# A change to a kernel

A Trainium2 kernel in raw Bass for eight cores. Each change is traced through the code before it is run; then its result is given, and at the end why.

## The inputs

From the reference program:

~~~python
kernel_name = 'mk_prb_d1_jaxref_1024_ee5abd'
def setup_inputs(seed: int = 0):
    np.random.seed(seed)
    _w = jnp.asarray
    def _L0_attn_setup():
        import jax, jax.numpy as jnp
        import numpy as np
        E = 1024
        H = 16
        D = E // H
        K = 17
        SCALE = D ** (-0.5)
        MAX_DIST = float(K // 2)
        MASK_PENALTY = 10000.0
        def _ln(x, g, b, eps=1e-05):
            mu = jnp.mean(x, axis=-1, keepdims=True)
            var = jnp.mean(jnp.square(x - mu), axis=-1, keepdims=True)
            return (x - mu) * jax.lax.rsqrt(var + eps) * g + b
        key = jax.random.key(seed)
        ks = jax.random.split(key, 6)
        def s(k, shape, std):
            return jax.random.normal(k, shape, jnp.float32) * std
        return {'x': jax.random.normal(ks[0], (4, 2048, E), jnp.float32), 'Wq': s(ks[1], (E, E), E ** (-0.5)), 'Wkv': s(ks[2], (E, 2 * E), E ** (-0.5)), 'q_g': jnp.ones((D,), jnp.float32), 'q_b': jnp.zeros((D,), jnp.float32), 'k_g': jnp.ones((D,), jnp.float32), 'k_b': jnp.zeros((D,), jnp.float32), 'Wwin': s(ks[3], (E, 2 * H), 0.1 * E ** (-0.5)), 'bwin': jnp.zeros((2 * H,), jnp.float32), 'Wout': s(ks[4], (E, E), E ** (-0.5))}
    _L0_attn_in = _L0_attn_setup()
    def _L0_ffn_setup():
        import jax, jax.numpy as jnp
        import numpy as np
        MANT_BITS = 8
        _PWL_X = jnp.linspace(-4.0, 4.0, 33, dtype=jnp.float32)
        _PWL_Y = 0.5 * _PWL_X * (1.0 + jax.lax.erf(_PWL_X / jnp.sqrt(jnp.float32(2.0))))
        def float2fix(x, mantissa_bits):
            s = jnp.float32(2.0 ** mantissa_bits)
            q = jnp.round(x * s) / s
            return x + jax.lax.stop_gradient(q - x)
        def pwlin_gelu_basic(x, mantissa_bits_in, mantissa_bits_out):
            xq = float2fix(x, mantissa_bits_in)
            y = jnp.interp(xq, _PWL_X, _PWL_Y)
            y = jnp.where(xq > 4.0, xq, jnp.where(xq < -4.0, jnp.float32(0.0), y))
            return float2fix(y, mantissa_bits_out)
        key = jax.random.key(seed)
        k_x, k_w1, k_b1, k_w2, k_b2 = jax.random.split(key, 5)
        dim, ff_dim = (1024, 4096)
        B, S = (32, 512)
        sc1 = 1.0 / np.sqrt(dim)
        sc2 = 1.0 / np.sqrt(ff_dim)
        return {'x': jax.random.normal(k_x, (B, S, dim), dtype=jnp.float32), 'w1': jax.random.uniform(k_w1, (dim, ff_dim), jnp.float32, -sc1, sc1), 'b1': jax.random.uniform(k_b1, (ff_dim,), jnp.float32, -sc1, sc1), 'w2': jax.random.uniform(k_w2, (ff_dim, dim), jnp.float32, -sc2, sc2), 'b2': jax.random.uniform(k_b2, (dim,), jnp.float32, -sc2, sc2)}
    _L0_ffn_in = _L0_ffn_setup()
    _d = {
        "L0_attn_x": _L0_attn_in["x"],
        "L0_attn_Wq": _L0_attn_in["Wq"],
        "L0_attn_Wkv": _L0_attn_in["Wkv"],
        "L0_attn_q_g": _L0_attn_in["q_g"],
        "L0_attn_q_b": _L0_attn_in["q_b"],
        "L0_attn_k_g": _L0_attn_in["k_g"],
        "L0_attn_k_b": _L0_attn_in["k_b"],
        "L0_attn_Wwin": _L0_attn_in["Wwin"],
        "L0_attn_bwin": _L0_attn_in["bwin"],
        "L0_attn_Wout": _L0_attn_in["Wout"],
        "L0_ffn_w1": _L0_ffn_in["w1"],
        "L0_ffn_b1": _L0_ffn_in["b1"],
        "L0_ffn_w2": _L0_ffn_in["w2"],
        "L0_ffn_b2": _L0_ffn_in["b2"],
    }
    _x0 = _d["L0_attn_x"]
    _d["L0_attn_x"] = jax.random.normal(jax.random.fold_in(jax.random.key(seed), 1), (4, 4096, 1024), dtype=_x0.dtype)
    del _x0
    return _d
~~~

## The kernel

This version passes the check below. Parts that the changes do not touch are left out, as marked.

~~~python
import numpy as np
import ml_dtypes
from contextlib import ExitStack
import concourse.bass as bass
import concourse.mybir as mybir
from concourse.bass_utils import run_bass_kernel_spmd
# ... lines 7 to 12 stand in the diff
B, L, E = 4, 4096, 1024
H, D = 16, 64
F = 4096
T = 2048
NT = 16
EC = 8
# ... lines 19 to 24 stand in the diff
    def __init__(self, sem):
        self.sem, self.n = sem, 0
    def step(self, ins):
        ins.then_inc(self.sem, 1)
        self.n += 1
    def join(self, eng):
        eng.wait_ge(self.sem, self.n)
def build_nc():
    nc = bass.Bass("TRN2", target_bir_lowering=False)
    xm = nc.dram_tensor("xm", [T, E], F32, kind="ExternalInput").ap()
    xh = nc.dram_tensor("xh", [16, E], F32, kind="ExternalInput").ap()
    mskin = nc.dram_tensor("mskin", [128, 16], F32, kind="ExternalInput").ap()
    Wq = nc.dram_tensor("Wq", [E, E], F32, kind="ExternalInput").ap()
    Wkv = nc.dram_tensor("Wkv", [E, 2 * E], F32, kind="ExternalInput").ap()
    Wwin = nc.dram_tensor("Wwin", [E, 2 * H], F32, kind="ExternalInput").ap()
    Wout = nc.dram_tensor("Wout", [E, E], F32, kind="ExternalInput").ap()
    w1 = nc.dram_tensor("w1", [E, F], F32, kind="ExternalInput").ap()
    w2 = nc.dram_tensor("w2", [F, E], F32, kind="ExternalInput").ap()
    qg2 = nc.dram_tensor("qg2", [128, 1], F32, kind="ExternalInput").ap()
    qb2 = nc.dram_tensor("qb2", [128, 1], F32, kind="ExternalInput").ap()
    kg2 = nc.dram_tensor("kg2", [128, 1], F32, kind="ExternalInput").ap()
    kb2 = nc.dram_tensor("kb2", [128, 1], F32, kind="ExternalInput").ap()
    b1c = nc.dram_tensor("b1c", [128, FC], F32, kind="ExternalInput").ap()
    bwin1 = nc.dram_tensor("bwin1", [128, 2 * H], F32, kind="ExternalInput").ap()
    b2r = nc.dram_tensor("b2r", [128, E], F32, kind="ExternalInput").ap()
# ... lines 50 to 55 stand in the diff
    Rmc = nc.inline_tensor(np.ascontiguousarray(rmv.astype(ml_dtypes.bfloat16)), name="Rmc").ap()
    c025 = nc.inline_tensor(np.full((128, 1), 0.25, np.float32), name="c025").ap()
# ... lines 58 to 106 stand in the diff
        def xnf(kc, c0, n):
            return g1[:, kc * 2048 + c0: kc * 2048 + c0 + n]
        def vshv(p0, pn, jt, c0, n):
            return g4[p0:p0 + pn, jt * 1024 + c0: jt * 1024 + c0 + n]
        g6w = g6[:].rearrange("p (kc j) -> p kc j", j=1024)
        s_const = sem("s_const")
        s_wq = sem("s_wq")
        s_w12b = sem("s_w12b")
        s_wwin = sem("s_wwin")
# ... lines 116 to 122 stand in the diff
        x_ld = [sem("x_ld0"), sem("x_ld1")]
        x_mv = sem("x_mv")
        x_sd = sem("x_sd")
        x_n = sem("x_n")
# ... lines 127 to 149 left out
        c_pn = sem("c_pn")
        c_ptr = sem("c_ptr")
        c_pt = sem("c_pt")
        c_av = sem("c_av")
# ... lines 154 to 176 stand in the diff
            @blk.sync
            def _(sync):
                for dst, src in ((cR, Rmc), (cI, ident), (c25, c025), (cep, ceps),
                                 (qgs, qg2), (qbs, qb2), (kgs, kg2), (kbs, kb2),
                                 (b1s, b1c), (mskt, mskin), (bwb, bwin1)):
                    sync.dma_start(out=dst[:], in_=src).then_inc(s_const, 16)
                for tt in range(NT):
# ... lines 184 to 186 left out
                    sync.dma_start(out=xr[:, sl * E:(sl + 1) * E],
                                   in_=xm[tt * 128:(tt + 1) * 128, :]).then_inc(x_ld[sl], 16)
                sync.dma_start(out=hx, in_=xh).then_inc(h_ld, 16)
            @blk.gpsimd
            def _(gp):
                gp.dma_start(out=g6w, in_=Wq.rearrange("(kc p) j -> p kc j", p=128)).then_inc(s_wq, 16)
                gp.dma_start(out=w1b, in_=w1).then_inc(s_w12b, 16)
                gp.dma_start(out=w2b, in_=w2).then_inc(s_w12b, 16)
# ... lines 195 to 197 left out
            def _(v):
# ... lines 199 to 202 left out
                for tt in range(NT + 1):
# ... lines 204 to 223 left out
                    v.tensor_scalar(xnt, xt, mv[:, 0:1], rs, ALU.subtract, ALU.mult).then_inc(x_n, 1)
# ... lines 225 to 229 left out
                    else:
                        v.tensor_copy(xnhf[:], PT[:, 1024:1152]).then_inc(x_cp, 1)
            @blk.scalar
            def _(a):
                a.wait_ge(s_const, 16 * NCONST)
                for tt in range(NT + 1):
# ... lines 236 to 238 left out
                    a.activation(stat[0:np_, s0 + 24:s0 + 25], stat[0:np_, s0 + 17:s0 + 18],
                                 AF.Sqrt, bias=cep[0:np_, :], scale=1.0).then_inc(x_sd, 1)
            @blk.tensor
            def _(pe):
                for tt in range(NT + 1):
# ... lines 244 to 247 left out
                    for kc in range(EC):
                        if tt < NT:
                            ins = pe.transpose(PT[:, kc * 128:(kc + 1) * 128],
                                               xnr[:, sl * E + kc * 128: sl * E + (kc + 1) * 128], cI[:])
                        else:
                            ins = pe.transpose(PT[:, 1024 + kc * 16:1024 + (kc + 1) * 16],
                                               hb16[:, kc * 128:(kc + 1) * 128], cI[0:16, 0:16])
                    ins.then_inc(x_tr, 1)
        def head_norm(v, u, src, sq, dst, np_, base):
# ... lines 257 to 267 left out
            v.tensor_tensor(c[1], c[4], c[3], ALU.subtract).then_inc(p_var, 1)
# ... lines 269 to 271 left out
            for h in range(H):
                ins = v.tensor_scalar(dst[:, h * D:(h + 1) * D], src[:, h * D:(h + 1) * D],
                                      c[2][:, h:h + 1], c[3][:, h:h + 1],
                                      ALU.subtract, ALU.mult)
            ins.then_inc(p_n, 1)
        for which in range(2):
            u0 = which * NT
            with nc.Block() as blk:
# ... lines 280 to 285 left out
                def _(pe):
                    pe.wait_ge(s_wq if which == 0 else s_wk, 16)
                    for tt in range(NT + 1):
                        if tt < NT:
# ... lines 290 to 292 left out
                            for kc in range(EC):
                                for s in range(2):
                                    ins = pe.matmul(
# ... lines 296 to 299 left out
                            ins.then_inc(p_mm, 1)
                        if tt >= 1:
# ... lines 302 to 305 left out
                            for kc in range(EC):
                                ins = pe.transpose(
                                    PT[:, kc * 128:(kc + 1) * 128],
                                    xnr[:, (t1 % 2) * E + kc * 128:(t1 % 2) * E + (kc + 1) * 128], cI[:])
                            ins.then_inc(p_tr, 1)
                @blk.scalar
                def _(a):
                    for tt in range(NT):
# ... lines 314 to 317 left out
                        a.activation(sm1[:, 0:E], PA[:, sl * 1024:(sl + 1) * 1024], AF.Silu).then_inc(p_silu, 1)
                        a.wait_ge(p_var, u + 1)
                        base = sl * 96
                        a.activation(st16[:, base + 80:base + 96], st16[:, base + 16:base + 32],
                                     AF.Sqrt, bias=cep[:], scale=1.0).then_inc(p_sd, 1)
                @blk.vector
                def _(v):
                    for tt in range(NT + 1):
# ... lines 326 to 328 left out
                        if tt >= 1:
# ... lines 330 to 339 left out
                            v.tensor_scalar(dst, srcp, gg[:], bb[:], ALU.mult, ALU.add).then_inc(p_cp, 1)
        with nc.Block() as blk:
# ... lines 342 to 346 left out
            def _(pe):
                pe.wait_ge(s_wv, 16)
                for tt in range(NT + 1):
# ... lines 350 to 353 left out
                    for kc in range(EC):
                        for s in range(2):
                            lhs = xnf(kc, tt * 128, 128) if tt < NT else xnhf[:, kc * 16:(kc + 1) * 16]
                            ins = pe.matmul(
# ... lines 358 to 360 left out
                    ins.then_inc(v_mm, 1)
            @blk.scalar
            def _(a):
                for tt in range(NT + 1):
# ... lines 365 to 369 left out
                    a.activation(xnr[0:m, sl * 1024:(sl + 1) * 1024],
                                 PA[0:m, sl * 1024:(sl + 1) * 1024], AF.Silu).then_inc(v_silu, 1)
# ... lines 372 to 385 left out
        with nc.Block() as blk:
# ... lines 387 to 391 left out
            def _(pe):
                pe.wait_ge(s_wk2, 16)
                for kc in range(EC):
                    for s in range(2):
                        ins = pe.matmul(PA[0:16, s * 512:(s + 1) * 512], xnhf[:, kc * 16:(kc + 1) * 16],
                                        g6[:, kc * 1024 + s * 512: kc * 1024 + (s + 1) * 512],
                                        start=(kc == 0), stop=(kc == EC - 1))
                ins.then_inc(p_mm, 1)
                pe.wait_ge(p_n, 33)
                for kc in range(EC):
                    ins = pe.transpose(PT[:, 1024 + kc * 16:1024 + (kc + 1) * 16],
                                       hb16[:, kc * 128:(kc + 1) * 128], cI[0:16, 0:16])
                ins.then_inc(p_tr, 1)
                pe.wait_ge(s_wwin, 16)
                for tt in range(NT):
                    pe.wait_ge(w_in, tt) if tt >= 1 else pe.wait_ge(p_silu, 33)
                    for kc in range(EC):
                        ins = pe.matmul(PA[:, 0:32], xnf(kc, tt * 128, 128), wwinb[:, kc * 32:(kc + 1) * 32],
                                        start=(kc == 0), stop=(kc == EC - 1))
                    ins.then_inc(w_mm, 1)
            @blk.scalar
            def _(a):
                a.wait_ge(p_mm, 33)
                a.activation(hx, PA[0:16, 0:1024], AF.Silu).then_inc(p_silu, 1)
# ... lines 416 to 418 left out
                for tt in range(NT):
# ... lines 420 to 422 left out
                    a.activation(sm1[:, 1024:1056], sm1[:, 1056:1088], AF.Tanh, scale=0.5).then_inc(w_th, 1)
# ... lines 424 to 450 left out
        with nc.Block() as blk:
            @blk.vector
            def _(v):
                nmx, sme, sme2 = stat[:, 0:8], stat[:, 16:24], stat[:, 32:40]
                for n in range(2 * NT):
                    tt, hg = n // 2, n % 2
                    for hh in range(8):
                        h = hg * 8 + hh
                        ins = v.tensor_scalar(Lg[:, hh * WJ:(hh + 1) * WJ], cR[:],
                                              width[:, tt * H + h:tt * H + h + 1],
                                              nshp[:, tt * H + h:tt * H + h + 1], ALU.subtract, ALU.mult)
                    ins.then_inc(c_arg, 1)
                    v.wait_ge(c_tanh, n + 1)
                    for rnd in range(4):
                        v.wait_ge(c_sc, 4 * n + rnd + 1)
                        ins = v.scalar_tensor_tensor(
                            lgv[:, rnd * 2:rnd * 2 + 2, :], sav[:, rnd * 2:rnd * 2 + 2, :], 5e3,
                            PA[:, 0:1024].rearrange("p (k j) -> p k j", j=512)[:, :, 0:WJ], ALU.mult, ALU.add)
                        ins.then_inc(c_lg, 1)
# ... lines 470 to 472 left out
                    v.tensor_tensor(sav, lgv, nmx.unsqueeze(2).broadcast_to([128, 8, WJ]), ALU.add).then_inc(c_sh, 1)
# ... lines 474 to 480 left out
                    v.tensor_tensor(pnb.rearrange("p (h j) -> p h j", j=256)[:, :, 0:WJ], lgv,
                                    sme2.unsqueeze(2).broadcast_to([128, 8, WJ]), ALU.mult).then_inc(c_pn, 1)
# ... lines 483 to 485 left out
                    v.tensor_copy(otmp[:, hg * 512:(hg + 1) * 512],
                                  PA[:, 1024 + hg * 512:1024 + (hg + 1) * 512]).then_inc(c_o, 1)
            @blk.scalar
            def _(a):
                for n in range(2 * NT):
                    tt, hg = n // 2, n % 2
                    a.wait_ge(c_arg, n + 1)
                    a.activation(sarg, Lg, AF.Tanh).then_inc(c_tanh, 1)
                    a.wait_ge(c_sh, n + 1)
                    a.activation(Lg, sarg, AF.Exp).then_inc(c_exp, 1)
                    a.wait_ge(c_ptr, n + 1)
                    if n >= 1:
                        a.wait_ge(c_av, n)
                    a.activation(ptsb, PT[:, 0:2048], AF.Copy).then_inc(c_pt, 1)
                    if hg == 1:
                        a.wait_ge(c_otr, tt + 1)
                        a.activation(g3[:].rearrange("p (kc t) -> p kc t", t=2048)[:, :, tt * 128:(tt + 1) * 128],
                                     PT[:, 0:1024].rearrange("p (kc t) -> p kc t", t=128), AF.Copy
                                     ).then_inc(c_ocp, 1)
            @blk.tensor
            def _(pe):
                for n in range(2 * NT):
                    tt, hg = n // 2, n % 2
                    for rnd in range(4):
                        if 4 * n + rnd >= 1:
                            pe.wait_ge(c_lg, 4 * n + rnd)
                        for k2 in range(2):
                            h = hg * 8 + rnd * 2 + k2
                            kc, p0 = h // 2, (h % 2) * 64
                            ins = pe.matmul(PA[:, k2 * 512:k2 * 512 + WJ],
                                            g2[p0:p0 + 64, kc * 2048 + tt * 128: kc * 2048 + tt * 128 + 128],
                                            g5[p0:p0 + 64, kc * 2064 + tt * 128: kc * 2064 + tt * 128 + WJ],
                                            start=True, stop=True)
                        ins.then_inc(c_sc, 1)
# ... lines 520 to 524 left out
                    for g in range(16):
                        ins = pe.transpose(PT[:, g * 128:(g + 1) * 128], pnb[:, g * 128:(g + 1) * 128], cI[:])
                    ins.then_inc(c_ptr, 1)
# ... lines 528 to 530 left out
                    for hh in range(8):
                        h = hg * 8 + hh
                        o_out = PA[:, 1024 + h * 64:1024 + (h + 1) * 64]
                        pe.matmul(o_out, ptsb[:, (2 * hh) * 128:(2 * hh + 1) * 128],
                                  vshv(0, 128, tt, h * 64, 64), start=True, stop=False)
                        ins = pe.matmul(o_out, ptsb[0:16, (2 * hh + 1) * 128:(2 * hh + 2) * 128],
                                        vshv(0, 16, tt + 1, h * 64, 64), start=False, stop=True)
                    ins.then_inc(c_av, 1)
                    if hg == 1:
                        pe.wait_ge(c_o, n + 1)
# ... lines 541 to 760 stand in the diff
           L0_ffn_w1, L0_ffn_b1, L0_ffn_w2, L0_ffn_b2):
    x = np.ascontiguousarray(np.asarray(L0_attn_x, dtype=np.float32))
    Wqv = np.ascontiguousarray(np.asarray(L0_attn_Wq, dtype=np.float32))
# ... lines 764 to 781 left out
    b2r = np.ascontiguousarray(np.broadcast_to(b2[None, :], (128, E)))
# ... lines 783 to 806 left out
    res = run_bass_kernel_spmd(nc, in_maps, core_ids=list(range(8)))
# ... lines 808 to 812 left out
~~~

## The check

Each version is built for the chip and then run in the instruction-level simulator with its race detector on. The run must end, and the outputs must be finite and agree with the reference within bounds. A version can fail by a data race, a semaphore race, a deadlock, NaN or inf, wrong values, a read of memory that it has not written, or a refusal by the build. The simulator fills memory that was never written with NaN and refuses most reads of bytes that still belong to an earlier tile.

## Change 1, to the kernel above

~~~diff
--- before.py
+++ after.py
@@ -7,6 +7,7 @@
 F32 = mybir.dt.float32
 BF16 = mybir.dt.bfloat16
 I32 = mybir.dt.int32
+I16 = mybir.dt.int16
 AF = mybir.ActivationFunctionType
 ALU = mybir.AluOpType
 AX = mybir.AxisListType
@@ -19,6 +20,7 @@
 FC = 32
 WJ = 144
 SEC = 512
+SB0 = 16512
 NSEC = 4
 _CACHE = {}
 class Raw:
@@ -50,6 +52,7 @@
     out = nc.dram_tensor("out", [T, E], F32, kind="ExternalOutput").ap()
     w1b = nc.dram_tensor("w1b", [E, F], BF16, kind="Internal").ap()
     w2b = nc.dram_tensor("w2b", [F, E], BF16, kind="Internal").ap()
+    res = nc.dram_tensor("res", [T, E], F32, kind="Internal").ap()
     ident = nc.inline_tensor(np.eye(128, dtype=ml_dtypes.bfloat16), name="ident").ap()
     rmv = np.abs(np.arange(WJ, dtype=np.float32)[None, :]
                  - (np.arange(128, dtype=np.float32)[:, None] + 8.0))
@@ -58,49 +61,47 @@
     ceps = nc.inline_tensor(np.full((128, 1), 1e-5, np.float32), name="ceps").ap()
     ctx = ExitStack()
     with ctx:
-        def sb(name, shape, dt):
-            return ctx.enter_context(nc.sbuf_tensor(name, shape, dt))
         def psalloc(name, shape, dt):
             return ctx.enter_context(nc.psum_tensor(name, shape, dt))
         def sem(name):
             return ctx.enter_context(nc.semaphore(name))
-        g1 = sb("g1", [128, 16384], BF16)
-        g2 = sb("g2", [128, 16384], BF16)
-        g3 = sb("g3", [128, 16384], BF16)
-        g4 = sb("g4", [128, 17408], BF16)
-        g5 = sb("g5", [128, 16512], BF16)
-        g6 = sb("g6", [128, 8192], BF16)
-        sm1 = sb("sm1", [128, 2048], F32)
-        cR = sb("cR", [128, WJ], BF16)
-        cI = sb("cI", [128, 128], BF16)
-        c25 = sb("c25", [128, 1], F32)
-        cep = sb("cep", [128, 1], F32)
-        qgs = sb("qgs", [128, 1], F32)
-        qbs = sb("qbs", [128, 1], F32)
-        kgs = sb("kgs", [128, 1], F32)
-        kbs = sb("kbs", [128, 1], F32)
-        b1s = sb("b1s", [128, FC], F32)
-        bwb = sb("bwb", [128, 2 * H], F32)
-        mskt = sb("mskt", [128, 16], F32)
-        wwinb = sb("wwinb", [128, EC * 2 * H], BF16)
-        xnhf = sb("xnhf", [128, EC * 16], BF16)
-        width = sb("width", [128, NT * H], F32)
-        nshp = sb("nshp", [128, NT * H], F32)
-        stat = sb("stat", [128, 128], F32)
-        st16 = sb("st16", [128, 192], F32)
-        xr = sb("xr", [128, 2 * E], F32)
-        xnr = sb("xnr", [128, 2 * E], BF16)
-        htmp = sb("htmp", [128, 128], BF16)
+        def at(name, off, shape, dt):
+            return nc.alloc_sbuf_tensor_at(name, shape, dt, offset=SB0 + off)
+        HID1, HID0, W1T, W2T = 32768, 65536, 98304, 163840
+        FW = W2T + 8192
+        g1 = at("g1", 0, [128, 16384], BF16)
+        g3 = at("g3", HID1, [128, 16384], BF16)
+        g2 = at("g2", 65536, [128, 16384], BF16)
+        g4 = at("g4", 98304, [128, 17408], BF16)
+        g5 = at("g5", 133120, [128, 16512], BF16)
+        g6 = at("g6", 166144, [128, 8192], BF16)
+        sm1 = at("sm1", 182528, [128, 2048], F32)
+        xr = at("xr", 190720, [128, 2 * E], F32)
+        xnr = at("xnr", 198912, [128, 2 * E], BF16)
+        cR = at("cR", 203008, [128, WJ], BF16)
+        cI = at("cI", 203296, [128, 128], BF16)
+        wwinb = at("wwinb", 203552, [128, EC * 2 * H], BF16)
+        xnhf = at("xnhf", 204064, [128, EC * 16], BF16)
+        width = at("width", 204320, [128, NT * H], F32)
+        nshp = at("nshp", 205344, [128, NT * H], F32)
+        stat = at("stat", 206368, [128, 128], F32)
+        st16 = at("st16", 206880, [128, 192], F32)
+        htmp = at("htmp", 207648, [128, 128], BF16)
+        bwb = at("bwb", 207904, [128, 2 * H], F32)
+        mskt = at("mskt", 208032, [128, 16], F32)
+        cep = at("cep", 208096, [128, 1], F32)
+        qgs = at("qgs", 208128, [128, 1], F32)
+        qbs = at("qbs", 208160, [128, 1], F32)
+        kgs = at("kgs", 208192, [128, 1], F32)
+        kbs = at("kbs", 208224, [128, 1], F32)
+        c25 = at("c25", 209920, [128, 1], F32)
+        b1s = at("b1s", 209952, [128, FC], F32)
         PA = psalloc("PA", [128, 2048], F32)
         PT = psalloc("PT", [128, 2048], BF16)
         PB = psalloc("PB", [128, 1024], F32)
-        g4f = g4[:].bitcast(F32)
-        g4i = g4[:].bitcast(I32)
-        g5f = g5[:].bitcast(F32)
-        g5i = g5[:].bitcast(I32)
+        PO = PT[:].bitcast(F32)
         g6f = g6[:].bitcast(F32)
         sm1b = sm1[:].bitcast(BF16)
-        xnri = xnr[:].bitcast(I32)
         hx = sm1[0:16, 0:E]
         hsq = sm1[0:16, E:2 * E]
         hb16 = xnr[0:16, 0:E]
@@ -116,7 +117,6 @@
         s_wk = sem("s_wk")
         s_wv = sem("s_wv")
         s_wk2 = sem("s_wk2")
-        s_wo = sem("s_wo")
         s_b2 = sem("s_b2")
         v_raw = sem("v_raw")
         a_raw = sem("a_raw")
@@ -154,23 +154,27 @@
         c_o = sem("c_o")
         c_otr = sem("c_otr")
         c_ocp = sem("c_ocp")
-        e_w1ld = [sem("e_w1ld0"), sem("e_w1ld1")]
-        e_w1mm = sem("e_w1mm")
-        e_hm = sem("e_hm")
-        e_act = sem("e_act")
-        e_dg = sem("e_dg")
-        e_yq = sem("e_yq")
-        e_g2 = [sem("e_g2_%d" % i) for i in range(3)]
-        e_w2ld = [sem("e_w2ld%d" % i) for i in range(4)]
-        e_w2mm = sem("e_w2mm")
-        e_wo = sem("e_wo")
-        e_sat = sem("e_sat")
-        e_xld = [sem("e_xld0"), sem("e_xld1")]
-        e_yo = sem("e_yo")
-        e_sof = sem("e_sof")
-        e_ga = sem("e_ga")
-        e_out = sem("e_out")
-        e_st = [sem("e_st0"), sem("e_st1")]
+        s_wo = [sem("s_wo0"), sem("s_wo1")]
+        f_w1ld = [sem("f_w1ld%d" % i) for i in range(8)]
+        f_w2ld = [sem("f_w2ld%d" % i) for i in range(4)]
+        f_w1mm = sem("f_w1mm")
+        f_hq = sem("f_hq")
+        f_ix = sem("f_ix")
+        f_act = sem("f_act")
+        f_dg = sem("f_dg")
+        f_yq = sem("f_yq")
+        f_hid = sem("f_hid")
+        f_w2mm = sem("f_w2mm")
+        f_womm = sem("f_womm")
+        f_silu_t = sem("f_silu_t")
+        f_silu = sem("f_silu")
+        f_r = sem("f_r")
+        f_xld = [sem("f_xld0"), sem("f_xld1")]
+        f_rst = [sem("f_rst0"), sem("f_rst1")]
+        f_rld = [sem("f_rld0"), sem("f_rld1")]
+        f_yo = sem("f_yo")
+        f_out = sem("f_out")
+        f_ost = [sem("f_ost0"), sem("f_ost1")]
         vraw, araw = Raw(v_raw), Raw(a_raw)
         NCONST = 11
         with nc.Block() as blk:
@@ -541,220 +545,243 @@
                         for kc in range(EC):
                             ins = pe.transpose(PT[:, kc * 128:(kc + 1) * 128], otmp[:, kc * 128:(kc + 1) * 128], cI[:])
                         ins.then_inc(c_otr, 1)
-        b2b = g6f[:, 3072:4096]
-        xet = g6f[:, 0:2 * SEC]
-        att = g6f[:, 2 * SEC:4 * SEC]
-        ott = g6f[:, 4 * SEC:6 * SEC]
-        def slot(i, whole=False):
-            return (g4i if whole else g4f)[:, i * 512:(i + 1) * 512]
-        def slot5(j, whole=False):
-            return (g5i if whole else g5f)[:, 4096 + j * 512: 4096 + (j + 1) * 512]
-        bHq = [slot(0, True), slot(1, True), slot(2, True)]
-        bm = [slot(3, True), slot(4, True), slot(5, True)]
-        bglo = [slot(6), slot(7), slot(8)]
-        bghi = [slot(9), slot(10), slot(11)]
-        bdg = [slot(14), slot(15), slot(16)]
-        bby = [slot5(0), slot5(1)]
-        bYq = [slot5(2, True), slot5(3, True), slot5(7, True)]
-        bii = slot5(4, True)
-        btd = slot5(5)
-        bmf = [slot(12), slot(13), slot5(6)]
-        bYo = [xnri[:, 0:512], xnri[:, 512:1024]]
-        def w1sb(sl):
-            return sm1b[:, sl * 1024:(sl + 1) * 1024]
-        def w2sb(s4):
-            return sm1b[:, 2048 + s4 * 512: 2048 + (s4 + 1) * 512]
+        hid = [at("hidA", HID0, [128, FC * SEC], BF16), at("hidB", HID1, [128, FC * SEC], BF16)]
+        w1t = at("w1t", W1T, [128, EC * F], BF16)
+        w2t = at("w2t", W2T, [128, 4 * 1024], BF16)
+        woA = at("woA", HID0 + 24 * 1024, [128, EC * 512], BF16)
+        woB = at("woB", W2T, [128, EC * 512], BF16)
+        b2b = at("b2b", FW, [128, E], F32)
+        att = [at("att%d" % i, FW + 4096 + 2048 * i, [128, 512], F32) for i in range(4)]
+        yo = [at("yo%d" % i, FW + 4096 + 2048 * i, [128, 512], I32) for i in range(4)]
+        xe = [at("xe%d" % i, FW + 12288 + 2048 * i, [128, 512], F32) for i in range(2)]
+        FB = FW + 16384
+        hq = [at("hq%d" % i, FB + 7168 * i, [128, 512], I32) for i in range(3)]
+        hm = [at("hm%d" % i, FB + 7168 * i, [128, 512], F32) for i in range(3)]
+        glo = [at("glo%d" % i, FB + 7168 * i + 2048, [128, 512], F32) for i in range(3)]
+        ghi = [at("ghi%d" % i, FB + 7168 * i + 4096, [128, 512], F32) for i in range(3)]
+        yq = [at("yq%d" % i, FB + 7168 * i + 4096, [128, 512], I32) for i in range(3)]
+        ix = [at("ix%d" % i, FB + 7168 * i + 6144, [128, 512], I16) for i in range(3)]
+        NG = FC * NSEC
+        def ps2(r):
+            return PA[:, r * 512:(r + 1) * 512]
+        def ps1(g):
+            return PB[:, (g % 2) * 512:(g % 2 + 1) * 512]
+        def pso(u):
+            return PO[:, (u % 2) * 512:(u % 2 + 1) * 512]
+        def rows(tt):
+            return slice(tt * 128, (tt + 1) * 128)
         with nc.Block() as blk:
-            def w2_load(sync, sec, dh, fc):
-                u = 64 * sec + 32 * dh + fc
-                if u >= 4:
-                    sync.wait_ge(e_w2mm, u - 3)
-                sync.dma_start(out=w2sb(u % 4), in_=w2b[fc * 128:(fc + 1) * 128, dh * 512:(dh + 1) * 512]
-                               ).then_inc(e_w2ld[u % 4], 16)
             @blk.sync
             def _(sync):
-                sync.dma_start(out=b2b, in_=b2r).then_inc(s_b2, 16)
+                def x_load(u):
+                    if u >= 2:
+                        sync.wait_ge(f_rst[u % 2], 16 * (u // 2))
+                    sync.dma_start(out=xe[u % 2][:], in_=xm[rows(u % 16), (u // 16) * 512:(u // 16 + 1) * 512]
+                                   ).then_inc(f_xld[u % 2], 16)
+                def w1_load(q):
+                    sync.dma_start(out=w1t[:].rearrange("p (kc f) -> p kc f", f=F)[:, :, q * 512:(q + 1) * 512],
+                                   in_=w1b.rearrange("(kc p) f -> p kc f", p=128)[:, :, q * 512:(q + 1) * 512]
+                                   ).then_inc(f_w1ld[q], 16)
+                def r_load(e):
+                    if e >= 2:
+                        sync.wait_ge(f_ost[e % 2], 16 * (e // 2))
+                    tt, dh = 4 * (e // 8) + e % 4, (e // 4) % 2
+                    sync.dma_start(out=xe[e % 2][:], in_=res[rows(tt), dh * 512:(dh + 1) * 512]
+                                   ).then_inc(f_rld[e % 2], 16)
+                def o_store(e):
+                    tt, dh = 4 * (e // 8) + e % 4, (e // 4) % 2
+                    sync.wait_ge(f_out, e + 1)
+                    sync.dma_start(out=out[rows(tt), dh * 512:(dh + 1) * 512], in_=xe[e % 2][:]
+                                   ).then_inc(f_ost[e % 2], 16)
                 sync.wait_ge(s_w12b, 32)
-                for sec in range(NSEC):
-                    for dh in range(2):
-                        for fc in range(FC):
-                            if dh == 1:
-                                w2_load(sync, sec, dh, fc)
-                                continue
-                            g = 32 * sec + fc
-                            if g >= 2:
-                                sync.wait_ge(e_w1mm, g - 1)
-                            sync.dma_start(
-                                out=w1sb(g % 2).rearrange("p (kc j) -> p kc j", j=128),
-                                in_=bass.AP(w1b.tensor, fc * 128, [[F, 128], [128 * F, EC], [1, 128]])
-                            ).then_inc(e_w1ld[g % 2], 16)
-                            if fc >= 4:
-                                w2_load(sync, sec, dh, fc - 4)
-                        if dh == 0:
-                            for fc in range(FC - 4, FC):
-                                w2_load(sync, sec, dh, fc)
-                        for r in range(4):
-                            q = 8 * sec + 4 * dh + r
-                            sl = q % 2
-                            x_t = xet[:, sl * SEC:(sl + 1) * SEC]
-                            rows = slice(sec * SEC + r * 128, sec * SEC + (r + 1) * 128)
-                            if q >= 2:
-                                sync.wait_ge(e_st[sl], 16 * (q // 2))
-                            sync.dma_start(out=x_t, in_=xm[rows, dh * 512:(dh + 1) * 512]).then_inc(e_xld[sl], 16)
-                            sync.wait_ge(e_out, q + 1)
-                            sync.dma_start(out=out[rows, dh * 512:(dh + 1) * 512], in_=x_t).then_inc(e_st[sl], 16)
-                sync.wait_ge(e_st[0], 16 * 16)
-                sync.wait_ge(e_st[1], 16 * 16)
-            def w2_mm(pe, sec, dh, fc):
-                u, g = 64 * sec + 32 * dh + fc, 32 * sec + fc
-                pe.wait_ge(e_w2ld[u % 4], 16 * (u // 4 + 1))
-                if dh == 0:
-                    pe.wait_ge(e_g2[g % 3], 16 * (g // 3 + 1))
-                if fc == 0 and u > 0:
-                    pe.wait_ge(e_out, 8 * sec + 4 * dh)
-                for r in range(4):
-                    ins = pe.matmul(PA[:, r * 512:(r + 1) * 512],
-                                    g2[:, fc * 512 + r * 128: fc * 512 + (r + 1) * 128], w2sb(u % 4),
-                                    start=(fc == 0), stop=(fc == FC - 1))
-                ins.then_inc(e_w2mm, 1)
+                w1_load(0)
+                x_load(0)
+                x_load(1)
+                w1_load(1)
+                sync.dma_start(out=b2b[:], in_=b2r).then_inc(s_b2, 16)
+                for u in range(32):
+                    if u % 4 == 0 and u // 4 + 2 < 8:
+                        w1_load(u // 4 + 2)
+                    sync.wait_ge(f_r, u + 1)
+                    sync.dma_start(out=res[rows(u % 16), (u // 16) * 512:(u // 16 + 1) * 512], in_=xe[u % 2][:]
+                                   ).then_inc(f_rst[u % 2], 16)
+                    if u + 2 < 32:
+                        x_load(u + 2)
+                sync.wait_ge(f_womm, 32)
+                for c in range(128):
+                    if c >= 4:
+                        sync.wait_ge(f_w2mm, c - 3)
+                    dh, j = (c // 16) % 2, c % 16
+                    sync.dma_start(out=w2t[:, (c % 4) * 1024:(c % 4 + 1) * 1024].rearrange("p (a n) -> p a n", a=2),
+                                   in_=w2b[j * 256:(j + 1) * 256, dh * 512:(dh + 1) * 512].rearrange(
+                                       "(a p) n -> p a n", p=128)).then_inc(f_w2ld[c % 4], 16)
+                    if c == 0:
+                        sync.wait_ge(f_rst[0], 16 * 16)
+                        sync.wait_ge(f_rst[1], 16 * 16)
+                    if c % 16 == 10:
+                        r_load(4 * (c // 16))
+                        r_load(4 * (c // 16) + 1)
+                    if c >= 16 and c % 16 == 6:
+                        e = 4 * (c // 16 - 1)
+                        o_store(e)
+                        r_load(e + 2)
+                        o_store(e + 1)
+                        r_load(e + 3)
+                    if c >= 16 and c % 16 == 7:
+                        e = 4 * (c // 16 - 1)
+                        o_store(e + 2)
+                        o_store(e + 3)
+                o_store(28)
+                r_load(30)
+                o_store(29)
+                r_load(31)
+                o_store(30)
+                o_store(31)
+                sync.wait_ge(f_ost[0], 16 * 16)
+                sync.wait_ge(f_ost[1], 16 * 16)
             @blk.tensor
             def _(pe):
-                for sec in range(NSEC):
-                    for dh in range(2):
-                        for fc in range(FC):
-                            if dh == 1:
-                                w2_mm(pe, sec, dh, fc)
-                                continue
-                            g = 32 * sec + fc
-                            pe.wait_ge(e_w1ld[g % 2], 16 * (g // 2 + 1))
+                for s in range(NSEC + 1):
+                    for i in range(FC):
+                        if s < NSEC:
+                            g = FC * s + i
+                            if s == 0 and i % 4 == 0:
+                                pe.wait_ge(f_w1ld[i // 4], 16)
                             if g >= 2:
-                                pe.wait_ge(e_hm, g - 1)
-                            if fc < 2 and sec > 0:
-                                pe.wait_ge(e_sat, 8 * sec)
+                                pe.wait_ge(f_hq, g - 1)
                             for kc in range(EC):
-                                ins = pe.matmul(PB[:, (g % 2) * 512:(g % 2 + 1) * 512],
-                                                w1sb(g % 2)[:, kc * 128:(kc + 1) * 128],
-                                                xnf(kc, sec * SEC, SEC), start=(kc == 0), stop=(kc == EC - 1))
-                            ins.then_inc(e_w1mm, 1)
-                            if fc >= 4:
-                                w2_mm(pe, sec, dh, fc - 4)
-                        if dh == 0:
-                            for fc in range(FC - 4, FC):
-                                w2_mm(pe, sec, dh, fc)
-                        pe.wait_ge(s_wo, 16)
-                        pe.wait_ge(e_hm, 32 * (sec + 1))
-                        for r in range(4):
-                            q = 8 * sec + 4 * dh + r
-                            if q >= 2:
-                                pe.wait_ge(e_sat, q - 1)
+                                ins = pe.matmul(ps1(g), w1t[:, kc * F + i * 128:kc * F + (i + 1) * 128],
+                                                xnf(kc, s * SEC, SEC), start=(kc == 0), stop=(kc == EC - 1))
+                            ins.then_inc(f_w1mm, 1)
+                        if s == 0:
+                            if i % 16 == 0:
+                                pe.wait_ge(s_wo[i // 16], 16)
+                            if i >= 2:
+                                pe.wait_ge(f_silu, i - 1)
+                            wo, tt = (woA, woB)[i // 16], i % 16
                             for kc in range(EC):
-                                ins = pe.matmul(PB[:, (q % 2) * 512:(q % 2 + 1) * 512],
-                                                g3[:, kc * 2048 + sec * SEC + r * 128: kc * 2048 + sec * SEC + r * 128 + 128],
-                                                g5[:, kc * 1024 + dh * 512: kc * 1024 + (dh + 1) * 512],
-                                                start=(kc == 0), stop=(kc == EC - 1))
-                            ins.then_inc(e_wo, 1)
-            def interpolate(v, g):
-                p3 = g % 3
-                v.wait_ge(e_dg, g + 1)
-                vraw.step(v.tensor_tensor(btd, bmf[p3], bdg[p3], ALU.mult))
-                vraw.join(v)
-                vraw.step(v.tensor_tensor(bby[g % 2], btd, bglo[p3], ALU.add))
-                vraw.join(v)
-                if g >= 3:
-                    v.wait_ge(e_g2[p3], 16 * (g // 3))
-                v.tensor_scalar(bYq[p3], bby[g % 2], 256.0, None, ALU.mult).then_inc(e_yq, 1)
+                                ins = pe.matmul(pso(i), g3[:, kc * 2048 + tt * 128:kc * 2048 + (tt + 1) * 128],
+                                                wo[:, kc * 512:(kc + 1) * 512], start=(kc == 0), stop=(kc == EC - 1))
+                            ins.then_inc(f_womm, 1)
+                            continue
+                        c = FC * (s - 1) + i
+                        grp, j = c // 16, i % 16
+                        pe.wait_ge(f_w2ld[c % 4], 16 * (c // 4 + 1))
+                        pe.wait_ge(f_hid, min(FC * (s - 1) + 2 * j + 2, NG))
+                        for a in range(2):
+                            fc = 2 * j + a
+                            for r in range(4):
+                                if fc == 0 and grp > 0:
+                                    pe.wait_ge(f_yo, 4 * (grp - 1) + r + 1)
+                                ins = pe.matmul(ps2(r), hid[(s - 1) % 2][:, fc * 512 + r * 128:fc * 512 + (r + 1) * 128],
+                                                w2t[:, (c % 4) * 1024 + a * 512:(c % 4) * 1024 + (a + 1) * 512],
+                                                start=(fc == 0), stop=(fc == FC - 1))
+                        ins.then_inc(f_w2mm, 1)
             @blk.vector
             def _(v):
+                def slope(g):
+                    v.wait_ge(f_dg, g + 1)
+                    vraw.join(v)
+                    vraw.step(v.scalar_tensor_tensor(ghi[g % 3][:], hm[g % 3][:], 4.0, ghi[g % 3][:], ALU.mult, ALU.mult))
+                def whole(g):
+                    vraw.join(v)
+                    v.scalar_tensor_tensor(yq[g % 3][:], glo[g % 3][:], 256.0, ghi[g % 3][:], ALU.mult, ALU.add
+                                           ).then_inc(f_yq, 1)
                 v.wait_ge(s_b2, 16)
-                vraw.step(v.tensor_scalar(b2b, b2b, 256.0, None, ALU.mult))
-                vraw.join(v)
-                for sec in range(NSEC):
-                    for dh in range(2):
-                        if dh == 0:
-                            for fc in range(FC):
-                                g = 32 * sec + fc
-                                p3 = g % 3
-                                v.wait_ge(e_w1mm, g + 1)
-                                if g >= 3:
-                                    v.wait_ge(e_act, g - 2)
-                                vraw.step(v.tensor_scalar(bHq[p3], PB[:, (g % 2) * 512:(g % 2 + 1) * 512], 256.0,
-                                                          b1s[:, fc:fc + 1], ALU.mult, ALU.add))
-                                vraw.join(v)
-                                v.tensor_scalar(bm[p3], bHq[p3], 63, None, ALU.bitwise_and).then_inc(e_hm, 1)
-                                if fc >= 2:
-                                    interpolate(v, g - 2)
-                            interpolate(v, 32 * sec + FC - 2)
-                            interpolate(v, 32 * sec + FC - 1)
-                        v.wait_ge(e_w2mm, 64 * sec + 32 * dh + 32)
+                vraw.step(v.tensor_scalar(b2b[:], b2b[:], 256.0, None, ALU.mult))
+                for st in range(FC * (NSEC + 1) + 1):
+                    s, i = st // FC, st % FC
+                    g = st
+                    if st > FC and st % 16 == 0:
+                        grp = (st - FC) // 16 - 1
+                        v.wait_ge(f_w2mm, 16 * (grp + 1))
+                        if grp == 0:
+                            vraw.join(v)
+                            v.wait_ge(f_r, 32)
                         for r in range(4):
-                            q = 8 * sec + 4 * dh + r
-                            sl = q % 2
-                            o_t = ott[:, sl * SEC:(sl + 1) * SEC]
-                            vraw.step(v.scalar_tensor_tensor(o_t, PA[:, r * 512:(r + 1) * 512], 1.0,
-                                                             b2b[:, dh * 512:(dh + 1) * 512], ALU.mult, ALU.add))
-                            vraw.join(v)
-                            v.tensor_copy(bYo[sl], o_t).then_inc(e_yo, 1)
-                            v.wait_ge(e_sof, q + 1)
-                            v.wait_ge(e_ga, q + 1)
-                            v.tensor_tensor(xet[:, sl * SEC:(sl + 1) * SEC], o_t, att[:, sl * SEC:(sl + 1) * SEC],
-                                            ALU.add).then_inc(e_out, 1)
+                            e = 4 * grp + r
+                            if e >= 4:
+                                v.wait_ge(f_out, e - 3)
+                            v.scalar_tensor_tensor(yo[r][:], ps2(r), 1.0, b2b[:, (grp % 2) * 512:(grp % 2 + 1) * 512],
+                                                   ALU.mult, ALU.add).then_inc(f_yo, 1)
+                    if g < NG:
+                        v.wait_ge(f_w1mm, g + 1)
+                        if g >= 3:
+                            v.wait_ge(f_act, g - 2)
+                        v.tensor_scalar(hq[g % 3][:], ps1(g), 256.0, b1s[:, i:i + 1], ALU.mult, ALU.add
+                                        ).then_inc(f_hq, 1)
+                    if 2 <= g < NG + 2:
+                        slope(g - 2)
+                    if 1 <= g < NG + 1:
+                        v.wait_ge(f_ix, g)
+                        v.wait_ge(f_hq, g)
+                        vraw.step(v.scalar_tensor_tensor(hm[(g - 1) % 3][:], ix[(g - 1) % 3][:], -64.0,
+                                                         hq[(g - 1) % 3][:], ALU.mult, ALU.add))
+                    if 2 <= g < NG + 2:
+                        whole(g - 2)
+                    if 1 <= st <= 32:
+                        u = st - 1
+                        v.wait_ge(f_silu_t, u + 1)
+                        v.scalar_tensor_tensor(att[u % 4][:], att[u % 4][:], 1.0, pso(u), ALU.add, ALU.mult
+                                               ).then_inc(f_silu, 1)
             @blk.scalar
             def _(a):
-                for sec in range(NSEC):
-                    for dh in range(2):
-                        if dh == 0:
-                            for fc in range(FC):
-                                g = 32 * sec + fc
-                                p3 = g % 3
-                                a.wait_ge(e_hm, g + 1)
-                                if g >= 1:
-                                    a.wait_ge(e_act, g)
-                                araw.step(a.activation(bii, bHq[p3], AF.Copy, bias=-63.0 / 128.0, scale=1.0 / 64.0))
-                                if g >= 3:
-                                    a.wait_ge(e_yq, g - 2)
-                                a.activation(bmf[p3], bm[p3], AF.Copy, scale=1.0 / 64.0)
-                                araw.join(a)
-                                a.activation(bglo[p3], bii, AF.Gelu, scale=0.25)
-                                a.activation(bghi[p3], bii, AF.Gelu, bias=c25[:], scale=0.25).then_inc(e_act, 1)
-                        for r in range(4):
-                            q = 8 * sec + 4 * dh + r
-                            sl = q % 2
-                            a.wait_ge(e_wo, q + 1)
-                            if q >= 2:
-                                a.wait_ge(e_out, q - 1)
-                            a.activation(att[:, sl * SEC:(sl + 1) * SEC], PB[:, sl * 512:(sl + 1) * 512], AF.Silu
-                                         ).then_inc(e_sat, 1)
-                            a.wait_ge(e_yo, q + 1)
-                            a.activation(ott[:, sl * SEC:(sl + 1) * SEC], bYo[sl], AF.Copy, scale=1.0 / 256.0
-                                         ).then_inc(e_sof, 1)
-            def y_store(gp, sec, fc):
-                g = 32 * sec + fc
-                gp.wait_ge(e_yq, g + 1)
-                if sec >= 1:
-                    gp.wait_ge(e_w2mm, 64 * (sec - 1) + 32 + fc + 1)
-                gp.dma_start(out=g2[:, fc * 512:(fc + 1) * 512], in_=bYq[g % 3]).then_inc(e_g2[g % 3], 16)
+                for st in range(NG + 3):
+                    g = st
+                    if g < NG:
+                        a.wait_ge(f_hq, g + 1)
+                        if g >= 3:
+                            a.wait_ge(f_yq, g - 2)
+                        a.activation(ix[g % 3][:], hq[g % 3][:], AF.Copy, bias=-63.0 / 128.0, scale=1.0 / 64.0
+                                     ).then_inc(f_ix, 1)
+                    if 3 <= g < NG + 3:
+                        c = g - 3
+                        s, i = c // FC, c % FC
+                        a.wait_ge(f_yq, c + 1)
+                        if s == 0 and i == 24:
+                            a.wait_ge(f_womm, 16)
+                        if s == 1 and i == 0:
+                            a.wait_ge(f_womm, 32)
+                        if s >= 2:
+                            a.wait_ge(f_w2mm, FC * (s - 1))
+                        a.activation(hid[s % 2][:, i * 512:(i + 1) * 512], yq[c % 3][:], AF.Copy).then_inc(f_hid, 1)
+                    if g < NG:
+                        a.wait_ge(f_ix, g + 1)
+                        a.activation(glo[g % 3][:], ix[g % 3][:], AF.Gelu, scale=0.25)
+                        if g >= 3:
+                            a.wait_ge(f_hid, g - 2)
+                        a.activation(ghi[g % 3][:], ix[g % 3][:], AF.Gelu, bias=c25[:], scale=0.25).then_inc(f_act, 1)
+                    if 1 <= st <= 32:
+                        u = st - 1
+                        a.wait_ge(f_womm, u + 1)
+                        if u >= 4:
+                            a.wait_ge(f_r, u - 3)
+                        a.activation(att[u % 4][:], pso(u), AF.Tanh, scale=0.5).then_inc(f_silu_t, 1)
             @blk.gpsimd
             def _(gp):
-                gp.dma_start(out=g5[:, 0:8192].rearrange("p (kc j) -> p kc j", j=1024),
-                             in_=Wout.rearrange("(kc p) j -> p kc j", p=128)).then_inc(s_wo, 16)
-                for sec in range(NSEC):
-                    for dh in range(2):
-                        if dh == 0:
-                            for fc in range(FC):
-                                g = 32 * sec + fc
-                                gp.wait_ge(e_act, g + 1)
-                                gp.tensor_tensor(bdg[g % 3], bghi[g % 3], bglo[g % 3], ALU.subtract).then_inc(e_dg, 1)
-                                if fc >= 3:
-                                    y_store(gp, sec, fc - 3)
-                            for fc in range(FC - 3, FC):
-                                y_store(gp, sec, fc)
-                        for r in range(4):
-                            q = 8 * sec + 4 * dh + r
-                            sl = q % 2
-                            a_t = att[:, sl * SEC:(sl + 1) * SEC]
-                            gp.wait_ge(e_sat, q + 1)
-                            gp.wait_ge(e_xld[sl], 16 * (q // 2 + 1))
-                            gp.tensor_tensor(a_t, a_t, xet[:, sl * SEC:(sl + 1) * SEC], ALU.add).then_inc(e_ga, 1)
+                def out_sum(e):
+                    gp.wait_ge(f_yo, e + 1)
+                    gp.wait_ge(f_rld[e % 2], 16 * (e // 2 + 1))
+                    gp.scalar_tensor_tensor(xe[e % 2][:], yo[e % 4][:], 1.0 / 256.0, xe[e % 2][:], ALU.mult, ALU.add
+                                            ).then_inc(f_out, 1)
+                for h, wo in enumerate((woA, woB)):
+                    gp.dma_start(out=wo[:].rearrange("p (kc j) -> p kc j", j=512),
+                                 in_=Wout.rearrange("(kc p) j -> p kc j", p=128)[:, :, h * 512:(h + 1) * 512]
+                                 ).then_inc(s_wo[h], 16)
+                for st in range(NG):
+                    g = st
+                    gp.wait_ge(f_act, g + 1)
+                    gp.tensor_tensor(ghi[g % 3][:], ghi[g % 3][:], glo[g % 3][:], ALU.subtract).then_inc(f_dg, 1)
+                    if 2 <= st < 34:
+                        u = st - 2
+                        gp.wait_ge(f_silu, u + 1)
+                        gp.wait_ge(f_xld[u % 2], 16 * (u // 2 + 1))
+                        gp.scalar_tensor_tensor(xe[u % 2][:], att[u % 4][:], 0.5, xe[u % 2][:], ALU.mult, ALU.add
+                                                ).then_inc(f_r, 1)
+                    if st > FC + 16 and st % 16 in (1, 2, 3, 4):
+                        out_sum(4 * ((st - FC) // 16 - 1) + st % 16 - 1)
+                for e in range(20, 32):
+                    out_sum(e)
     return nc
 def kernel(L0_attn_x, L0_attn_Wq, L0_attn_Wkv, L0_attn_q_g, L0_attn_q_b,
            L0_attn_k_g, L0_attn_k_b, L0_attn_Wwin, L0_attn_bwin, L0_attn_Wout,
~~~

### Trace

1. The hunks, in diff order.
 - Header: adds `I16` and `SB0 = 16512`.
 - DRAM: adds the internal tensor `res`.
 - SBUF: replaces scoped tensors by `at(...)` at fixed offsets. Adds `PO` over `PT` and drops the `g4f`/`g5f`/`xnri` views.
 - Semaphores: `s_wo` becomes a pair and the `e_*` set becomes an `f_*` set.
 - Last block: new buffers `hid`, `w1t`, `w2t`, `woA/B`, `att`/`yo`, `xe`, `hq`/`hm`, `glo`, `ghi`/`yq`, `ix`; new programs for all five engines.

2. Space. The highest tensor is `b1s` at 209952, 128 bytes, so it ends at 210080. Adding 16512 gives 226592, against 224 KiB = 229376. The three temporaries start at FB = 188416 and span 3 × 7168 = 21504, ending at 209920, exactly where `c25` starts. Early neighbours abut: `g4` ends at 133120, `g5` at 166144, `g6` at 182528, `xnr` at 203008. No early pair overlaps. The aliases are across blocks only. Closed.

3. PSUM. `PA` has four banks, `PT` two and `PB` two, for eight in all. `pso(u)` takes 512 fp32, one bank of `PT`. `ps1(g)` is reused after `pe.wait_ge(f_hq, g - 1)`, meaning tile g-2 has been read. `pso(i)` is reused after `f_silu` i-1, meaning tile i-2 has been read by both engines, since the vector engine waits on `f_silu_t` first. For `PA`, `f_yo` at 4(grp-1)+r+1 covers the previous group's bank r. The Trainium skill demands ordering by bank, and these waits give it.

4. Aliased weights. `woA` lies at HID0+24576, chunks 24 to 31 of `hidA`. The first such write comes after `if s == 0 and i == 24: a.wait_ge(f_womm, 16)`. `hidB` covers `g3` and waits for `f_womm` 32. `woB` shares bytes with `w2t`, whose loads follow `sync.wait_ge(f_womm, 32)`. Reuse of `hidA` at s = 2 waits `f_w2mm` ≥ 32, which is all of section 0. No unordered overlap.

5. Interpolation slots. Does `hq(g)` overwrite `hm(g-3)` too soon? `slope(g-3)` ran in trip g-1, and `whole(g-3)` joined on it. Scalar overwrites `ix`/`glo` after `f_yq` g-2, and `ghi` (also `yq`) after `f_hid` g-2. The arithmetic is 256·glo + 4·(hq − 64·ix)·(ghi − glo), matching the removed form, whose remainder was divided by 64. Closed.

6. The x and residual slots. `x_load(u+2)` waits `f_rst[u%2]` at 16·((u+2)//2), the number of stores so far on that parity. With two slots and one semaphore each, two DMAs never share a semaphore in flight. Reads of `res` follow the waits for 256 on both `f_rst`. `yo` reuses `att` only after `v.wait_ge(f_r, 32)`. These are sound as ordering; whether `f_r` ever reaches 32 is traced next.

7. First trips of section 0. PE at i = 0 needs `f_w1ld[0]` and `s_wo[0]`, both issued without waits beyond `s_w12b`. gpsimd at st = 2 waits `f_act` ≥ 3, then produces `f_r` = 1 for u = 0. In general `f_r` = u+1 comes at st = u+2, after `gp.wait_ge(f_act, g + 1)` with g = u+2. So the residual sum for u needs tile g = u+2 to have gone through PE, vector and scalar.
 - Middle trip: `w1_load(5)` is issued at u = 12, after `f_r` ≥ 12, which is u = 11 and needs g = 13. PE first needs chunk 5 at i = 20. Closed.

8. End of section 0. Do the lagging sums cross into section 1? For u = 31, st = 33, and gpsimd waits for `f_act` ≥ 34, so tile g = 33 must be finished by scalar. That requires `f_hq` ≥ 34, hence `f_w1mm` ≥ 34, hence PE's first-layer matmul with s = 1, i = 1.

9. PE at that point. With s = 1, i = 0 it issues g = 32 and increments `f_w1mm` to 33. It does not take the `s == 0` branch with its `continue`, so it goes to c = 0 and executes `pe.wait_ge(f_w2ld[c % 4], 16 * (c // 4 + 1))`, that is `f_w2ld[0]` ≥ 16. Only after that wait can it reach i = 1 and g = 33.

10. Who raises `f_w2ld[0]`? Only sync's second loop, `for c in range(128)`, whose first DMA is c = 0. It stands after the whole loop `for u in range(32)`, which executes `sync.wait_ge(f_r, u + 1)` each trip. At u = 31 that is `f_r` ≥ 32. No prefetch of `w2t` exists before that loop, and no other engine issues that load.

11. Testing for an escape. Could `f_r` reach 32 otherwise? Its only increment is gpsimd's sum in `if 2 <= st < 34`, 32 increments, the last at st = 33. Within that trip the `f_act` wait and the subtraction precede it in program order.
 - `f_act` is incremented once per g by scalar. Scalar at g = 33 first executes `a.wait_ge(f_hq, g + 1)`, that is 34.
 - Vector increments `f_hq` for g = 33 after `v.wait_ge(f_w1mm, g + 1)`, also 34.
 - PE has supplied only 33.
 - Tile 32 does complete, so u = 30 completes at st = 32 and `f_r` stops at 31.

 The cycle is therefore: sync waits for `f_r` 32; gpsimd for `f_act` 34; scalar for `f_hq` 34; vector for `f_w1mm` 34; PE for `f_w2ld[0]`, which sync has yet to issue. Every engine's position is fixed by its program, so no timing avoids it.

12. Remaining places, briefly. The output loop at c = 22 stores e = 0, produced at gpsimd st = 49, which needs g = 49 and second-layer tiles up to c = 16, already loaded; it would flow. The last sums, e = 20 to 31, follow gpsimd's main loop. `r_load` counts match `f_ost`. The 16-bit `ix` is in SBUF, and gpsimd's new `scalar_tensor_tensor` has SBUF operands only, so its ban on PSUM is kept. The Trainium skill does not say whether the builder accepts that instruction on gpsimd.

13. Weighing. No earlier race or space fault was found, and the build question has no evidence against the kernel. The circular wait at the boundary between section 0 and section 1 is certain on every schedule: the two-trip lag of the residual sum needs tile 33, while PE cannot pass c = 0 without a weight load queued behind that sum. The forecast is a hang.

Verdict before the run: it deadlocks (chance of passing: 3 in 100).

### Result

The version was refused by the build.

~~~text
ValueError: I-12551: Engine Pool is invalid for TensorScalarPtr instruction. Must be DVE. A scalar_tensor_tensor runs only on the Vector engine (DVE), and the compiler refuses the program. Use nc.vector.scalar_tensor_tensor
  line 811, in kernel: _CACHE["nc"] = build_nc()
  line 760, in build_nc: @blk.gpsimd
  line 779, in _: gp.scalar_tensor_tensor(xe[u % 2][:], att[u % 4][:], 0.5, xe[u % 2][:], ALU.mult, ALU.add
~~~

## Trying a fix

The message says that a `scalar_tensor_tensor` issued on Pool is refused, since that instruction belongs to the Vector engine. The quoted line is the residual sum `gp.scalar_tensor_tensor(xe[u % 2][:], att[u % 4][:], 0.5, ...)`, which change 1 added. Step 12 left this build question open. The same slip stands in `out_sum(e)`, which scales `yo` by `1.0 / 256.0`; it is called later in the trips, so the build stopped before it. Both sums must run on `nc.vector` with the same waits and increments. The refusal also hid the cycle of steps 8 to 11, which sits in the residual sum's place. If the vector engine issues it directly after `f_silu`, sum u comes in trip u + 1, so `f_r` reaches 32 in trip 32, before tile 33 is needed. Splitting the sum on Pool would keep that cycle. The output sums keep their trips 1 to 4 of each sixteen, and only 28 to 31 follow the loop.

~~~diff
--- before.py
+++ after.py
@@ -680,4 +680,9 @@
             @blk.vector
             def _(v):
+                def out_sum(e):
+                    v.wait_ge(f_yo, e + 1)
+                    v.wait_ge(f_rld[e % 2], 16 * (e // 2 + 1))
+                    v.scalar_tensor_tensor(xe[e % 2][:], yo[e % 4][:], 1.0 / 256.0, xe[e % 2][:], ALU.mult, ALU.add
+                                           ).then_inc(f_out, 1)
                 def slope(g):
                     v.wait_ge(f_dg, g + 1)
@@ -725,4 +730,12 @@
                         v.scalar_tensor_tensor(att[u % 4][:], att[u % 4][:], 1.0, pso(u), ALU.add, ALU.mult
                                                ).then_inc(f_silu, 1)
+                        v.wait_ge(f_silu, u + 1)
+                        v.wait_ge(f_xld[u % 2], 16 * (u // 2 + 1))
+                        v.scalar_tensor_tensor(xe[u % 2][:], att[u % 4][:], 0.5, xe[u % 2][:], ALU.mult, ALU.add
+                                               ).then_inc(f_r, 1)
+                    if st > FC + 16 and st % 16 in (1, 2, 3, 4):
+                        out_sum(4 * ((st - FC) // 16 - 1) + st % 16 - 1)
+                for e in range(28, 32):
+                    out_sum(e)
             @blk.scalar
             def _(a):
@@ -760,9 +773,4 @@
             @blk.gpsimd
             def _(gp):
-                def out_sum(e):
-                    gp.wait_ge(f_yo, e + 1)
-                    gp.wait_ge(f_rld[e % 2], 16 * (e // 2 + 1))
-                    gp.scalar_tensor_tensor(xe[e % 2][:], yo[e % 4][:], 1.0 / 256.0, xe[e % 2][:], ALU.mult, ALU.add
-                                            ).then_inc(f_out, 1)
                 for h, wo in enumerate((woA, woB)):
                     gp.dma_start(out=wo[:].rearrange("p (kc j) -> p kc j", j=512),
@@ -773,14 +781,4 @@
                     gp.wait_ge(f_act, g + 1)
                     gp.tensor_tensor(ghi[g % 3][:], ghi[g % 3][:], glo[g % 3][:], ALU.subtract).then_inc(f_dg, 1)
-                    if 2 <= st < 34:
-                        u = st - 2
-                        gp.wait_ge(f_silu, u + 1)
-                        gp.wait_ge(f_xld[u % 2], 16 * (u // 2 + 1))
-                        gp.scalar_tensor_tensor(xe[u % 2][:], att[u % 4][:], 0.5, xe[u % 2][:], ALU.mult, ALU.add
-                                                ).then_inc(f_r, 1)
-                    if st > FC + 16 and st % 16 in (1, 2, 3, 4):
-                        out_sum(4 * ((st - FC) // 16 - 1) + st % 16 - 1)
-                for e in range(20, 32):
-                    out_sum(e)
     return nc
 def kernel(L0_attn_x, L0_attn_Wq, L0_attn_Wkv, L0_attn_q_g, L0_attn_q_b,
~~~

No `scalar_tensor_tensor` remains on Pool. The new risk is that the vector engine now waits for loads. Sum e + 2 of a group needs sync to pass its c % 16 == 6, hence `f_w2mm` three tiles into the next group; the vector trip's own `f_w1mm` wait already implies those tiles, and the last trips hold back no input of PE. `f_r` and `f_out` still end at 32. What is left is mainly an unseen fault in the untested block. Chance of passing: 77 in 100.

The patched version passed the check.

The run confirms that the refusal is gone and that both sums work on the vector engine; it was not run on a chip. The circular wait was never run alone. The patch cures the fault, but gives up the two sums on Pool and their overlap with vector work. "Both sums must run on `nc.vector`" is too strong: Pool may add by `tensor_tensor`, with the factor elsewhere. "Splitting the sum on Pool would keep that cycle" holds only while the last sum stands behind the wait for `f_act` 34; one trip earlier, behind `f_act` 33, Pool would not close it.

## Why change 1 failed

The deciding rule is the builder's: a `scalar_tensor_tensor` runs on the Vector engine only, wherever its operands lie and whatever their shapes. Before the change no printed line broke this rule: the printed Pool arithmetic was plain `gp.tensor_tensor`, while the attention block's `scalar_tensor_tensor` was issued by `v`.

On a chip. The build refuses this version, so no program exists and nothing reaches a chip.

The trace in hindsight. Step 13 is the one that failed. Step 12 met the instruction, settled its operands with "SBUF operands only", and left acceptance on gpsimd unsettled; step 13 then dropped the matter with "the build question has no evidence against the kernel". An open question was weighed as if it were permission. The fused instruction issued by `v` in the attention block was a hint, not proof.

The deadlock of steps 8 to 11 recounts correctly but was not run, since a build refusal precedes any hang; the ranking was the error. The patched version lacks the cycle: the vector engine issues the last residual sum in trip 32, where it needs `f_silu` 32 and its x load, not `f_act` 34.

Step 2 also holds a false sentence, "The aliases are across blocks only". Inside the last block `hm` shares bytes with `hq`, `yq` with `ghi`, `yo` with `att`, `woA` with `hidA` and `woB` with `w2t`, as steps 4 to 6 then treat them; `hidB` also overwrites `g3`, which that block still reads.

To carry over. When a change moves fused arithmetic to gpsimd, check that the builder admits that opcode on Pool, apart from where its operands lie: `scalar_tensor_tensor` is accepted on the Vector engine only. A build refusal outranks any hang found in the same trace.
